# A change to a kernel

A Trainium2 kernel in Tile for eight cores. Each change is traced through the code before it is run; then its result is given, and at the end why.

## The inputs

From the reference program:

~~~python
kernel_name = 'mk_vit_tower_d1_tok_img256_r4_f80869'
~~~

The reference program's inputs, by name, type and shape, before any split over the cores:

~~~text
x: bfloat16 [16, 1, 224, 224]
L0_tok_W: bfloat16 [64, 64]
L0_tok_b: bfloat16 [64]
L0_attn_W_ih: bfloat16 [64, 64]
L0_attn_W_hh: bfloat16 [64, 64]
L0_attn_b_ih: bfloat16 [64]
L0_attn_b_hh: bfloat16 [64]
L0_ffn_gate_w: bfloat16 [64, 16]
L0_ffn_gate_b: bfloat16 [16]
L0_ffn_w1: bfloat16 [16, 64, 128]
L0_ffn_b1: bfloat16 [16, 128]
L0_ffn_w2: bfloat16 [16, 128, 64]
L0_ffn_b2: bfloat16 [16, 64]
L0_ffn_gamma: bfloat16 [64]
L0_ffn_beta: bfloat16 [64]
~~~

## The kernel

This version passes the check below.

~~~python
from contextlib import ExitStack
import ml_dtypes
import numpy as np
import concourse.bass as bass
from concourse import mybir
F32 = mybir.dt.float32
BF16 = mybir.dt.bfloat16
F16 = mybir.dt.float16
ACTF = mybir.ActivationFunctionType
ALU = mybir.AluOpType
PSUM = bass.MemoryType.PSUM
T, E = 16, 16
CH = [(0, 4), (4, 4), (8, 4), (12, 4)]
EPS = 1e-5
def input_shard_spec():
    return {"x": (None, None, ("core_a", "core_b"), "hbm")}
def _constants():
    q = np.zeros((64, 64), np.float64)
    for m in range(63):
        q[m, : m + 1] = 1.0
        q[m, m + 1] = -(m + 1)
        q[m] /= np.sqrt((m + 1) * (m + 2))
    qt = q.T
    c = np.zeros((128, 6, 128), np.float64)
    c[:64, 0, :64] = qt
    c[:64, 0, 64:] = qt
    c[64, 0, 63] = 1.0
    c[64, 0, 127] = 1.0
    c[:, 1, :] = np.eye(128)
    for j in range(2):
        s = slice(64 * j, 64 * j + 64)
        c[64 * j : 64 * j + 63, 2, j] = 1.0 / 64
        c[64 * j : 64 * j + 64, 2, 2 + j] = 1.0 / 64
        c[s, 3, s] = qt
        c[s, 4, s] = q
        c[s, 5, :64] = np.eye(64)
        c[s, 5, 64:] = np.eye(64)
    return c.reshape(128, 768).astype(np.float16)
def _selectors():
    c = np.zeros((68, 17, 128), np.float16)
    for j in range(2):
        for e in range(17):
            c[17 * j + e, e, 64 * j : 64 * j + 63] = 1.0
            c[34 + 17 * j + e, e, 64 * j + 63] = 1.0
    return c.reshape(68, 17 * 128)
def kernel(tc, ins, outs):
    with tc.manual_schedule():
        _body(tc, ins, outs)
def _body(tc, ins, outs):
    nc = tc.nc
    out = outs[0]
    PE, ACT, DVE, POOL, SP = nc.tensor, nc.scalar, nc.vector, nc.gpsimd, nc.sync
    cdram = nc.inline_tensor(_constants(), name="kconst")
    sdram = nc.inline_tensor(_selectors(), name="ksel")
    idram = nc.inline_tensor(np.eye(128).astype(ml_dtypes.bfloat16), name="kident")
    plan = []
    def at(t, fn, *a, **k):
        plan.append((t, len(plan), lambda: fn(*a, **k)))
    def run():
        for _, _, fn in sorted(plan, key=lambda p: p[:2]):
            fn()
    with ExitStack() as ctx:
        pool = ctx.enter_context(tc.tile_pool(name="sb", bufs=1))
        wk = ctx.enter_context(tc.tile_pool(name="wk", bufs=2))
        ps = ctx.enter_context(tc.tile_pool(name="ps", bufs=1, space=PSUM))
        dp = ctx.enter_context(tc.tile_pool(name="dp", bufs=1, space=bass.MemoryType.DRAM))
        def sb(shape, dt, name):
            return pool.tile(shape, dt, name=name)
        def bank(name, tag, shape=(128, 512), dt=F32):
            return ps.tile(list(shape), dt, name=name, tag=tag, bufs=4 if tag == "z" else 1)
        def mm(o, lhsT, rhs, start, stop):
            PE.matmul(o, lhsT=lhsT, rhs=rhs, start=start, stop=stop, skip_group_check=True)
        def mm1(o, lhsT, rhs):
            PE.matmul(o, lhsT=lhsT, rhs=rhs, start=True, stop=True)
        xin = sb([112, 8, 112], BF16, "xin")
        identb = sb([128, 128], BF16, "identb")
        cstA = sb([128, 3, 128], F16, "cstA")
        cstB = sb([128, 3, 128], F16, "cstB")
        sel = sb([68, 17, 128], F16, "sel")
        W = sb([64, 2, 64], BF16, "W")
        Wih = sb([64, 64], BF16, "Wih")
        Whh = sb([64, 2, 64], BF16, "Whh")
        bcol = sb([65, 1], BF16, "bcol")
        bhc = sb([128, 1], BF16, "bhc")
        boc = sb([128, 1], BF16, "boc")
        gamb = sb([128, 1], BF16, "gamb")
        w1r = sb([65, 16, 128], BF16, "w1r")
        gwr = sb([64, 16], BF16, "gwr")
        gbr = sb([98, 16], BF16, "gbr")
        w2r = sb([128, 16, 64], BF16, "w2r")
        b2r = sb([128, 2, 64], BF16, "b2r")
        def two(name):
            return ins[name][:, :].unsqueeze(1).broadcast_to([64, 2, 64])
        def col(name):
            return ins[name][:].unsqueeze(1)
        dum = sb([1, 2], F32, "dum")
        nhalf = sb([98, 4], F32, "nhalf")
        WqB = sb([128, 128], F16, "WqB")
        WTB = sb([128, 128], BF16, "WTB")
        WhhB = sb([128, 128], BF16, "WhhB")
        WihB = sb([128, 128], F16, "WihB")
        gqB = sb([128, 32], F16, "gqB")
        GG = [sb([98, 2, 128], F16, f"GG{k}") for k in range(2)]
        c3 = cdram[:, :].rearrange("p (s c) -> p s c", s=6)
        SP.dma_start(out=xin[:], in_=ins["x"][:, 0].rearrange("t (i p) w -> (t i) p w", p=8))
        ACT.dma_start(out=cstA[:], in_=c3[:, 0:3])
        DVE.memset(dum[:, 0:1], 0.0)
        ACT.activation(out=dum[:, 1:2], in_=dum[:, 0:1], func=ACTF.Tanh)
        SP.dma_start(out=W[:], in_=two("L0_tok_W"))
        for t_ in (WqB, WihB, WhhB, WTB, gqB, b2r):
            DVE.memset(t_[:], 0.0)
        DVE.memset(bcol[64:65, :], 1.0)
        POOL.dma_start(out=bcol[0:64, :], in_=col("L0_tok_b"))
        SP.dma_start(out=Wih[:], in_=ins["L0_attn_W_ih"][:, :])
        SP.dma_start(out=Whh[:], in_=two("L0_attn_W_hh"))
        POOL.dma_start(out=bhc[0:64, :], in_=col("L0_attn_b_ih"))
        POOL.dma_start(out=bhc[64:128, :], in_=col("L0_attn_b_hh"))
        SP.dma_start(out=cstB[:], in_=c3[:, 3:6])
        SP.dma_start(out=w2r[:], in_=ins["L0_ffn_w2"].rearrange("e f h -> f e h"))
        SP.dma_start(out=w1r[0:64], in_=ins["L0_ffn_w1"].rearrange("e h f -> h e f"))
        SP.dma_start(out=w1r[64:65], in_=ins["L0_ffn_b1"][:, :].unsqueeze(0))
        SP.dma_start(out=gwr[:], in_=ins["L0_ffn_gate_w"][:, :])
        SP.dma_start(out=gbr[:], in_=ins["L0_ffn_gate_b"][:].unsqueeze(0).broadcast_to([98, 16]))
        SP.dma_start(out=sel[:], in_=sdram[:, :].rearrange("p (s c) -> p s c", s=17))
        SP.dma_start(out=b2r[34:50, 0, :], in_=ins["L0_ffn_b2"][:, :])
        SP.dma_start(out=b2r[51:67, 1, :], in_=ins["L0_ffn_b2"][:, :])
        for j in (0, 64):
            SP.dma_start(out=gamb[j : j + 64, :], in_=col("L0_ffn_gamma"))
        SP.dma_start(out=boc[0:64, :], in_=col("L0_ffn_beta"))
        SP.dma_start(out=boc[64:128, :], in_=col("L0_tok_b"))
        SP.dma_start(out=identb[:], in_=idram[:, :])
        POOL.memset(nhalf[:], -0.5)
        for k in range(2):
            POOL.memset(GG[k][:], 0.0)
            POOL.memset(GG[k][:, :, 50:51], 1.0)
            POOL.memset(GG[k][:, :, 67:68], 1.0)
        C1, IDH = cstA[:, 0, :], cstA[:, 1, :]
        V12, V3 = cstA[:, 2, 0:2], cstA[:, 2, 2:4]
        QTB, QB, DUP = cstB[:, 0, :], cstB[:, 1, :], cstB[:, 2, :]
        Wd = W[:].rearrange("d a k -> d (a k)")
        Whd = Whh[:].rearrange("d a k -> d (a k)")
        def blk(dst, src, w=64, e1=DVE.tensor_copy, e2=DVE.tensor_copy):
            e1(out=dst[0:64, 0:w], in_=src[0:64])
            e2(out=dst[64:128, w : 2 * w], in_=src[64:128])
        xp = sb([112, 7, 2, 8, 8], BF16, "xp")
        xT = sb([128, T, 7, 7], BF16, "xT")
        ihT = sb([64, 64], BF16, "ihT")
        S = {}
        def xp_copy(a, cp):
            cp(
                out=xp[:, :, a],
                in_=xin[:].rearrange("n p (j a q) -> n j a p q", a=2, q=8)[:, :, a],
            )
        def wq():
            S["wq"] = bank("wq", "y0")
            mm1(S["wq"][:, 0:64], Wd, C1[0:64, 0:64])
            blk(WqB, S["wq"][:, 0:64])
        def transposes(h):
            j0, j1 = ((0, 4), (4, 7))[h]
            S["xt", h] = bank(f"xt{h}", "z", (128, 4, 112))
            for j in range(j0, j1):
                mm1(
                    S["xt", h][:, j - j0, :], xp[:, j].rearrange("n a p q -> n (a p q)"),
                    IDH[0:112, 0:112],
                )
        def xT_copy(h, t0, t1, cp):
            j0, j1 = ((0, 4), (4, 7))[h]
            src = S["xt", h][:, 0 : j1 - j0, 7 * t0 : 7 * t1]
            cp(
                out=xT[:, t0:t1, :, j0:j1].rearrange("k t i j -> k (t i) j"),
                in_=src.rearrange("k j n -> k n j"),
            )
        def wih_a():
            S["wi"] = bank("wi", "y1")
            mm1(S["wi"][0:64, 0:64], Wih[:], IDH[0:64, 0:64])
            ACT.copy(out=ihT[:], in_=S["wi"][0:64, 0:64])
        def wih_b():
            S["wh"] = bank("wh", "y0")
            mm1(S["wh"][:, 0:64], C1[0:64, :], ihT[:])
            mm1(S["wh"][:, 64:128], Whd, IDH[0:64, 0:64])
            blk(WihB, S["wh"][:, 0:64])
            blk(WhhB, S["wh"][:, 64:128])
        def xTs(t0, n):
            return xT[:, t0 : t0 + n].rearrange("k t i j -> k (t i j)")
        at(2.8, wq)
        at(2.81, xp_copy, 0, DVE.tensor_copy)
        at(2.82, xp_copy, 1, ACT.copy)
        at(3.2, transposes, 0)
        at(3.5, transposes, 1)
        at(3.6, xT_copy, 0, 0, 4, DVE.tensor_copy)
        at(3.7, xT_copy, 1, 0, 4, ACT.copy)
        at(4.2, xT_copy, 0, 4, 16, DVE.tensor_copy)
        at(4.3, xT_copy, 1, 4, 16, ACT.copy)
        at(4.5, wih_a)
        at(5.0, wih_b)
        def var_mm(sq, var_w, v_ps, n):
            for k in range(n):
                mm1(v_ps[:, 2 * k : 2 * k + 2], sq[:, 98 * k : 98 * k + 98], var_w)
        def eps_add(v_ps, n, name):
            vs = wk.tile([98, 2 * n], F32, name=f"vs{name}", tag=f"vs{n}")
            DVE.tensor_scalar(out=vs[:], in0=v_ps, scalar1=EPS, scalar2=None, op0=ALU.add)
            return vs
        def rsqrt(vs, n, name, dt):
            rs = wk.tile([98, 2 * n], dt, name=f"rs{name}", tag=f"rs{n}{dt}")
            POOL.tensor_tensor(out=rs[:], in0=vs[:], in1=nhalf[:, 0 : 2 * n], op=ALU.pow)
            return rs
        def spread(rs, b_ps, n):
            for k in range(n):
                for j in range(2):
                    mm1(
                        b_ps[64 * j : 64 * j + 64, 98 * k : 98 * k + 98],
                        rs[:, 2 * k + j : 2 * k + j + 1].broadcast_to([98, 64]), IDH[0:98, 0:98],
                    )
        u1 = [sb([128, 196], F16, f"u1_{g}") for g in range(4)]
        def bias_q(o, n):
            return (o, C1[0:65, :], bcol[:].broadcast_to([65, n]))
        def ln1(g, t):
            def h_mm():
                S["h", g] = bank(f"h{g}", "z", (128, 196))
                mm(*bias_q(S["h", g][:], 196), True, False)
                mm(S["h", g][:], WqB[:], xTs(4 * g, 4), False, True)
            def square():
                S["sq", g] = wk.tile([128, 196], BF16, name=f"sqa{g}", tag="sq")
                ACT.activation(out=S["sq", g][:], in_=S["h", g][:], func=ACTF.Square)
            def v1_copy():
                S["v1", g] = wk.tile([128, 196], F32, name=f"v1_{g}", tag=f"v1_{g}", bufs=1)
                DVE.tensor_copy(out=S["v1", g][:], in_=S["h", g][:])
            def var():
                S["vb", g] = bank(f"vb{g}", "m")
                var_mm(S["sq", g], V12, S["vb", g][0:98, 0:4], 2)
            def eps():
                S["vs", g] = eps_add(S["vb", g][0:98, 0:4], 2, f"a{g}")
            def pw():
                S["rs", g] = rsqrt(S["vs", g], 2, f"a{g}", F16)
            def spr():
                S["sp", g] = bank(f"sp{g}", "z", (128, 196))
                spread(S["rs", g], S["sp", g], 2)
            def mul():
                DVE.tensor_tensor(out=u1[g][:], in0=S["v1", g][:], in1=S["sp", g][:], op=ALU.mult)
            def x_part():
                if g % 2 == 0:
                    S["rnn", g // 2] = bank(f"rnn{g // 2}", "r", (128, 8, 49))
                    mm(
                        S["rnn", g // 2][:].rearrange("k t n -> k (t n)"), DUP,
                        bhc[:].broadcast_to([128, 392]), True, False,
                    )
                dst = S["rnn", g // 2][:, 4 * (g % 2) : 4 * (g % 2) + 4].rearrange("k t n -> k (t n)")
                mm(dst, WihB[:], u1[g][:], False, False)
            at(t, h_mm)
            at(t + 0.35, square)
            at(t + 0.4, v1_copy)
            at(t + 0.7, var)
            at(t + 0.95, eps)
            at(t + 1.15, pw)
            at(t + 2.3, spr)
            at(t + 2.65, mul)
            return x_part
        T_LN = 4.1
        T_R = 7.3
        SR = 0.52
        xpart = [ln1(g, T_LN + 1.05 * g) for g in range(4)]
        for g in range(4):
            at(max(T_LN + 1.05 * g + 3.05, T_R + 8 * SR * (g // 2) - 0.25), xpart[g])
        R = [sb([128, n, 49], F16, f"R{c}") for c, (t0, n) in enumerate(CH)]
        where = [(c, t - t0) for c, (t0, n) in enumerate(CH) for t in range(t0, t0 + n)]
        def rnn_step(t):
            dst = S["rnn", t // 8][:, t % 8, :]
            if t:
                c, tl = where[t - 1]
                mm(dst, WhhB[:], R[c][:, tl, :], False, True)
            c, tl = where[t]
            ACT.activation(out=R[c][:, tl, :], in_=dst, func=ACTF.Tanh)
        for t in range(T):
            at(T_R + SR * t, rnn_step, t)
        w1q = sb([128, 16, 128], F16, "w1q")
        gbf = sb([98, 4, 16], F32, "gbf")
        w2c = sb([128, 16, 64], BF16, "w2c")
        b2c = sb([128, 2, 64], F32, "b2c")
        b2h = sb([128, 128], F16, "b2h")
        gamf = sb([128, 1], F32, "gamf")
        def w1_prep(k):
            p_ = bank(f"w1p{k}", "z")
            mm1(p_[:], C1[0:65, :], w1r[:, 4 * k : 4 * k + 4, :].rearrange("h e f -> h (e f)"))
            DVE.tensor_scalar(
                out=w1q[:, 4 * k : 4 * k + 4, :].rearrange("h e f -> h (e f)"), in0=p_[:],
                scalar1=0.5, scalar2=None, op0=ALU.mult,
            )
        def gq_prep():
            p_ = bank("gqp", "y1")
            mm1(p_[:, 0:16], C1[0:64, :], gwr[:])
            blk(gqB, p_[:, 0:16], 16)
            POOL.tensor_copy(out=gbf[:], in_=gbr[:].unsqueeze(1).broadcast_to([98, 4, 16]))
        def center(dst, src, n, name):
            s_ = sb([128, n], F32, f"cs{name}")
            DVE.reduce_sum(out=s_[:], in_=src, axis=mybir.AxisListType.X)
            POOL.tensor_scalar(out=s_[:], in0=s_[:], scalar1=1.0 / 64, scalar2=None, op0=ALU.mult)
            POOL.tensor_tensor(
                out=dst, in0=src, in1=s_[:].unsqueeze(2).broadcast_to([128, n, 64]), op=ALU.subtract
            )
        def w2_prep():
            center(w2c[:], w2r[:], 16, "w2")
        def b2_prep():
            center(b2c[:], b2r[:], 2, "b2")
            POOL.tensor_scalar(
                out=b2h[:], in0=b2c[:].rearrange("k a h -> k (a h)"), scalar1=0.5, scalar2=None,
                op0=ALU.mult,
            )
            POOL.tensor_copy(out=gamf[:], in_=gamb[:])
        def wt_prep():
            p_ = bank("wtp", "y0")
            mm1(p_[:, 0:64], Wd, IDH[0:64, 0:64])
            blk(WTB, p_[:, 0:64])
        at(T_R + 0.3, gq_prep)
        for k in range(4):
            at(T_R + 0.5 + 0.7 * k, w1_prep, k)
        at(T_R + 3.4, w2_prep)
        at(T_R + 6.0, b2_prep)
        at(T_R + 5.0, wt_prep)
        v16 = [sb([128, 49 * n], F16, f"v16_{c}") for c, (t0, n) in enumerate(CH)]
        gT = [sb([128, 49 * n], F16, f"gT{c}") for c, (t0, n) in enumerate(CH)]
        gB, gdr = {}, {}
        for c, (t0, n) in enumerate(CH):
            if c:
                gB[c] = sb([128, 17, 49 * n], F16, f"gB{c}")
                gdr[c] = dp.tile([68, 49 * n], F16, name=f"gdr{c}")
        def gate(c, t):
            t0, n = CH[c]
            cw, nk = 49 * n, n // 2
            G = 2 * nk
            L = {}
            gg = GG[c % 2]
            sc = gg[:, 0:nk, 0:34].rearrange("n k (a e) -> n k a e", a=2)
            gp = gg[:, 0:nk, 34:68].rearrange("n k (a e) -> n k a e", a=2)
            def q_mm():
                L["q"] = bank(f"q{c}", "y1" if c == 1 else "m")
                L["qp"], L["vp"] = L["q"][:, 0:cw], L["q"][0:98, 200 : 200 + G]
                mm(*bias_q(L["qp"], cw), True, False)
                mm(L["qp"], WqB[:], xTs(t0, n), False, False)
                mm(L["qp"], QTB, R[c][:].rearrange("k t n -> k (t n)"), False, True)
            def v_copy():
                DVE.tensor_copy(out=v16[c][:], in_=L["qp"])
            def square():
                L["sq"] = wk.tile([128, cw], BF16, name=f"sqb{c}", tag="sqb")
                DVE.tensor_tensor(out=L["sq"][:], in0=v16[c][:], in1=v16[c][:], op=ALU.mult)
            def var():
                for k in range(nk):
                    mm1(
                        L["q"][0:98, 256 + 32 * k : 288 + 32 * k], v16[c][:, 98 * k : 98 * k + 98],
                        gqB[:],
                    )
                var_mm(L["sq"], V12, L["vp"], nk)
            def eps():
                L["vs"] = eps_add(L["vp"], nk, f"b{c}")
            def pw():
                L["rs"] = rsqrt(L["vs"], nk, f"b{c}", F32)
                L["rs4"] = L["rs"][:].rearrange("n (k a) -> n k a", k=nk)
            def rs_col():
                POOL.tensor_copy(out=sc[:, :, :, 16], in_=L["rs4"])
            def scale():
                L["lr"] = wk.tile([98, G, 16], F32, name=f"lr{c}", tag="lr")
                DVE.tensor_tensor(
                    out=L["lr"][:],
                    in0=L["q"][0:98, 256 : 256 + 16 * G].rearrange("n (g e) -> n g e", g=G),
                    in1=L["rs"][:].unsqueeze(2).broadcast_to([98, G, 16]), op=ALU.mult,
                )
            def bias():
                L["lg"] = wk.tile([98, G, 16], F32, name=f"lg{c}", tag="lg")
                DVE.tensor_tensor(out=L["lg"][:], in0=L["lr"][:], in1=gbf[:, 0:G], op=ALU.add)
            def top():
                L["mx"] = wk.tile([98, G, 8], F32, name=f"mx{c}", tag="mx")
                for k in range(G):
                    DVE.max(out=L["mx"][:, k, :], in_=L["lg"][:, k, :])
            def mean():
                L["sm"] = wk.tile([98, G], F32, name=f"sm{c}", tag="sm")
                DVE.tensor_tensor(
                    out=L["sm"][:], in0=L["mx"][:, :, 0], in1=L["mx"][:, :, 1], op=ALU.add
                )
            def mask():
                L["mk"] = wk.tile([98, G, 16], F32, name=f"mk{c}", tag="mk")
                DVE.tensor_tensor(
                    out=L["mk"][:], in0=L["lg"][:],
                    in1=L["mx"][:, :, 1:2].broadcast_to([98, G, 16]), op=ALU.is_ge,
                )
            def diff():
                L["dl"] = wk.tile([98, G, 16], F32, name=f"dl{c}", tag="dl")
                DVE.scalar_tensor_tensor(
                    out=L["dl"][:], in0=L["sm"][:].unsqueeze(2).broadcast_to([98, G, 16]),
                    scalar=-0.5, in1=L["lg"][:], op0=ALU.mult, op1=ALU.add,
                )
            def tanh():
                L["th"] = wk.tile([98, G, 16], F32, name=f"th{c}", tag="th")
                ACT.activation(out=L["th"][:], in_=L["dl"][:], func=ACTF.Tanh)
            def plain():
                for a in range(2):
                    DVE.scalar_tensor_tensor(
                        out=gp[:, :, a, 0:16],
                        in0=L["th"][:].rearrange("n (k a) e -> n k a e", a=2)[:, :, a, :],
                        scalar=1.0, in1=L["mk"][:].rearrange("n (k a) e -> n k a e", a=2)[:, :, a, :],
                        op0=ALU.add, op1=ALU.mult,
                    )
            def scaled():
                DVE.tensor_tensor(
                    out=sc[:, :, :, 0:16], in0=gp[:, :, :, 0:16],
                    in1=L["rs4"].unsqueeze(3).broadcast_to([98, nk, 2, 16]), op=ALU.mult,
                )
            def trans():
                L["t"] = bank(f"t{c}", "m", (128, cw))
                for k in range(nk):
                    mm1(L["t"][:, 98 * k : 98 * k + 98], gg[:, k, :], IDH[0:98, 0:98])
            def g_copy():
                ACT.copy(out=gT[c][:], in_=L["t"][:])
            def put():
                SP.dma_start(out=gdr[c][:], in_=gT[c][0:68, :])
            def get(j):
                for r0, r1, d0, d1 in ((17 * j, 17 * j + 17, 0, 63), (34 + 17 * j, 51 + 17 * j, 63, 64)):
                    SP.dma_start(
                        out=gB[c][64 * j + d0 : 64 * j + d1].rearrange("p e n -> p (e n)"),
                        in_=gdr[c][r0:r1, :].rearrange("e n -> (e n)").unsqueeze(0)
                        .broadcast_to([d1 - d0, 17 * cw]),
                    )
            for dt, fn in (
                (0.27, q_mm), (0.65, v_copy), (1.0, square), (1.25, var), (1.45, eps), (1.65, pw),
                (2.8, rs_col), (2.75, scale), (3.0, bias), (3.2, top), (3.6, mean), (3.7, mask),
                (3.85, diff), (4.05, tanh), (4.35, plain), (4.65, scaled), (4.9, trans), (5.25, g_copy),
            ):
                at(t + dt, fn)
            if c:
                at(t + 5.6, put)
                at(t + 7.6, get, 0)
                at(t + 7.65, get, 1)
        def moe(c, t, P, tx):
            t0, n = CH[c]
            cw = 49 * n
            ge = 392 // cw
            NG = 16 // ge
            L = {}
            def xs_alloc():
                L["xs"] = wk.tile([128, 17, cw], F16, name=f"xs{c}", tag=f"xs{n}")
            def xs_psum(e0, ne):
                b_ = bank(f"gb{c}_{e0}", "z", (128, ge, cw))
                for e in range(ne):
                    mm1(b_[:, e], sel[:, e0 + e, :], gT[c][0:68, :])
                DVE.tensor_tensor(
                    out=L["xs"][:, e0 : e0 + ne, :],
                    in0=v16[c][:].unsqueeze(1).broadcast_to([128, ne, cw]), in1=b_[:, 0:ne], op=ALU.mult,
                )
            def xs_sbuf(e0, ne):
                DVE.tensor_tensor(
                    out=L["xs"][:, e0 : e0 + ne, :],
                    in0=v16[c][:].unsqueeze(1).broadcast_to([128, ne, cw]),
                    in1=gB[c][:, e0 : e0 + ne, :], op=ALU.mult,
                )
            def first(p):
                if p == 0:
                    L["y"] = [bank(f"y{c}_{r}", f"y{r}", (128, cw)) for r in range(2)]
                L["z", p] = [bank(f"z{c}_{p}_{j}", "z", (128, ge, cw)) for j in range(2)]
                for el in range(ge):
                    e = ge * p + el
                    for j in range(2):
                        for f in range(2):
                            mm(
                                L["z", p][j][64 * f : 64 * f + 64, el],
                                w1q[64 * j : 64 * j + 64, e, 64 * f : 64 * f + 64],
                                L["xs"][64 * j : 64 * j + 64, e, :], True, True,
                            )
            def evac(p, j):
                h_ = wk.tile([128, ge * cw], BF16, name=f"h{c}_{p}_{j}", tag="h", bufs=8)
                L["h", p, j] = h_
                hd = h_[:].rearrange("f (e n) -> f e n", e=ge)
                if j == 1 and p % 2 == 1:
                    DVE.tensor_relu(out=hd, in_=L["z", p][j][:])
                else:
                    ACT.activation(out=hd, in_=L["z", p][j][:], func=ACTF.Relu)
            def second(p):
                for el in range(ge):
                    e = ge * p + el
                    for j in range(2):
                        for r in range(2):
                            mm(
                                L["y"][r][64 * j : 64 * j + 64, :],
                                w2c[64 * r : 64 * r + 64, e, :],
                                L["h", p, j][64 * r : 64 * r + 64, el * cw : (el + 1) * cw],
                                e == 0, e == 15 and r == 1,
                            )
            def rest():
                mm(L["y"][0][:], b2h[:], gT[c][:], False, False)
                mm(L["y"][0][:], QB, L["xs"][:, 16, :], False, True)
            if c == 0:
                at(tx, xs_alloc)
                for p in range(NG):
                    at(tx + max(0, p - 1) * P, xs_psum, ge * p, ge)
                at(tx + NG * P, xs_psum, 16, 1)
            else:
                at(tx, xs_alloc)
                for p in range(NG):
                    ne = ge if p < NG - 1 else ge + 1
                    at(tx + (p + 0.5) * P, xs_sbuf, ge * p, ne)
            for p in range(NG):
                at(t + p * P, first, p)
                at(t + p * P + 0.4, evac, p, 0)
                at(t + p * P + 0.41, evac, p, 1)
                at(t + (p + 2) * P + 0.05, second, p)
            at(t + (NG + 1) * P + 0.1, rest)
            return L
        mine = [sb([98, n // 2, 128], BF16, f"mine{c}") for c, (t0, n) in enumerate(CH)]
        recv = [[sb([14, 8, 896], BF16, f"recv{c}_{k}") for k in range(n // 2)] for c, (t0, n) in enumerate(CH)]
        def finish(c, t, M, cc):
            t0, n = CH[c]
            cw, nk = 49 * n, n // 2
            L = {}
            def res():
                L["b"] = bank(f"ob{c}", "r")
                L["hr"], L["vp"] = L["b"][:, 256 : 256 + cw], L["b"][0:98, 200 : 200 + 2 * nk]
                mm(L["hr"], DUP, boc[:].broadcast_to([128, cw]), True, False)
                mm(L["hr"], WTB[:], xTs(t0, n), False, False)
                mm(L["hr"], IDH, R[c][:].rearrange("k t n -> k (t n)"), False, True)
            def half():
                L["y1"] = wk.tile([128, cw], F32, name=f"y1_{c}", tag="y1")
                ACT.copy(out=L["y1"][:], in_=M["y"][1][:])
            def total():
                L["yy"] = wk.tile([128, cw], F32, name=f"yy{c}", tag="yy")
                DVE.tensor_tensor(out=L["yy"][:], in0=L["y1"][:], in1=M["y"][0][:], op=ALU.add)
            def square():
                L["sq"] = wk.tile([128, cw], BF16, name=f"sqc{c}", tag="sqc")
                ACT.activation(out=L["sq"][:], in_=L["yy"][:], func=ACTF.Square)
            def var():
                var_mm(L["sq"], V3, L["vp"], nk)
            def eps():
                L["vs"] = eps_add(L["vp"], nk, f"c{c}")
            def pw():
                L["rs"] = rsqrt(L["vs"], nk, f"c{c}", F16)
            def spr():
                spread(L["rs"], L["b"][:, 0:cw], nk)
            def norm():
                L["t1"] = wk.tile([128, cw], F32, name=f"t1{c}", tag="t1")
                DVE.scalar_tensor_tensor(
                    out=L["t1"][:], in0=L["yy"][:], scalar=gamf[:, 0:1], in1=L["b"][:, 0:cw],
                    op0=ALU.mult, op1=ALU.mult,
                )
            def add():
                L["o"] = wk.tile([128, cw], BF16, name=f"o{c}", tag="o")
                DVE.tensor_tensor(out=L["o"][:], in0=L["t1"][:], in1=L["hr"], op=ALU.add)
            def trans():
                L["op"] = bank(f"op{c}", "r", (98, nk, 128), BF16)
                for k in range(nk):
                    PE.transpose(L["op"][:, k, :], L["o"][:, 98 * k : 98 * k + 98], identb[:])
            def m_copy():
                ACT.copy(out=mine[c][:], in_=L["op"][:])
            def send():
                L["inc"] = 0
                for k in range(nk):
                    L["inc"] += cc.remote_dma_broadcast_einops(
                        recv[c][k][:], mine[c][:, k, :], remote_sem=cc.sems[c],
                        repeat="R (p j) f -> S p R (j f)", sizes={"j": 7},
                    )
            def store():
                cc.wait_inc(cc.sems[c], L["inc"], acquire=[r[:] for r in recv[c]])
                for k in range(nk):
                    for tl in range(2):
                        (SP, ACT)[tl].dma_start(
                            out=out[t0 + 2 * k + tl].rearrange("(a i b j) d -> i a (b j d)", a=4, i=7, b=2),
                            in_=recv[c][k][7 * tl : 7 * tl + 7].rearrange("i (a b) f -> i a (b f)", a=4),
                        )
            for dt, fn in (
                (-0.5, res), (0.0, half), (0.35, total), (0.75, square), (1.1, var), (1.35, eps),
                (1.5, pw), (2.6, spr), (2.95, norm), (3.3, add), (3.6, trans), (3.95, m_copy),
                (4.3, send), (6.5, store),
            ):
                at(t + dt, fn)
        with tc.collective(
            replica_groups=[list(range(8))], shared_outs=[r[:] for rc in recv for r in rc], sems=len(CH)
        ) as cc:
            P = 0.72
            tm = 0
            for c, (t0, n) in enumerate(CH):
                tg = max(T_R + SR * (t0 + n - 1), (0, 0, 16.4, 21.8)[c])
                gate(c, tg)
                ready = tg + 6.3 if c == 0 else tg + 11.2
                tm = max(ready, tm)
                NG = 16 // (392 // (49 * n))
                M = moe(c, tm, P, tm - 0.9 if c == 0 else max(tm - NG * P * 0.75, tg + 10.5))
                finish(c, tm + (NG + 2.3) * P, M, cc)
                tm += NG * P
            run()
~~~

## The check

Each version is built for the chip and then run in the instruction-level simulator with its race detector on. The run must end, and the outputs must be finite and agree with the reference within bounds. A version can fail by a data race, a semaphore race, a deadlock, NaN or inf, wrong values, a read of memory that it has not written, or a refusal by the build. The simulator fills memory that was never written with NaN and refuses most reads of bytes that still belong to an earlier tile. Tile gives a tile its slot at its first write; tiles of one tag take their slots in the order in which the code first writes them, while other ready work may be reordered; a deadlock over slots is found when the kernel is built.

## Change 1, to the kernel above

~~~diff
--- before.py
+++ after.py
@@ -115,10 +115,10 @@
         SP.dma_start(out=Whh[:], in_=two("L0_attn_W_hh"))
         POOL.dma_start(out=bhc[0:64, :], in_=col("L0_attn_b_ih"))
         POOL.dma_start(out=bhc[64:128, :], in_=col("L0_attn_b_hh"))
+        SP.dma_start(out=w1r[0:64], in_=ins["L0_ffn_w1"].rearrange("e h f -> h e f"))
+        SP.dma_start(out=w1r[64:65], in_=ins["L0_ffn_b1"][:, :].unsqueeze(0))
         SP.dma_start(out=cstB[:], in_=c3[:, 3:6])
         SP.dma_start(out=w2r[:], in_=ins["L0_ffn_w2"].rearrange("e f h -> f e h"))
-        SP.dma_start(out=w1r[0:64], in_=ins["L0_ffn_w1"].rearrange("e h f -> h e f"))
-        SP.dma_start(out=w1r[64:65], in_=ins["L0_ffn_b1"][:, :].unsqueeze(0))
         SP.dma_start(out=gwr[:], in_=ins["L0_ffn_gate_w"][:, :])
         SP.dma_start(out=gbr[:], in_=ins["L0_ffn_gate_b"][:].unsqueeze(0).broadcast_to([98, 16]))
         SP.dma_start(out=sel[:], in_=sdram[:, :].rearrange("p (s c) -> p s c", s=17))
@@ -175,24 +175,24 @@
             mm1(S["wi"][0:64, 0:64], Wih[:], IDH[0:64, 0:64])
             ACT.copy(out=ihT[:], in_=S["wi"][0:64, 0:64])
         def wih_b():
-            S["wh"] = bank("wh", "y0")
+            S["wh"] = bank("wh", "y1")
             mm1(S["wh"][:, 0:64], C1[0:64, :], ihT[:])
             mm1(S["wh"][:, 64:128], Whd, IDH[0:64, 0:64])
             blk(WihB, S["wh"][:, 0:64])
             blk(WhhB, S["wh"][:, 64:128])
         def xTs(t0, n):
             return xT[:, t0 : t0 + n].rearrange("k t i j -> k (t i j)")
-        at(2.8, wq)
         at(2.81, xp_copy, 0, DVE.tensor_copy)
-        at(2.82, xp_copy, 1, ACT.copy)
-        at(3.2, transposes, 0)
-        at(3.5, transposes, 1)
-        at(3.6, xT_copy, 0, 0, 4, DVE.tensor_copy)
-        at(3.7, xT_copy, 1, 0, 4, ACT.copy)
-        at(4.2, xT_copy, 0, 4, 16, DVE.tensor_copy)
+        at(2.82, xp_copy, 1, DVE.tensor_copy)
+        at(2.9, wq)
+        at(3.3, transposes, 0)
+        at(3.6, transposes, 1)
+        at(3.9, xT_copy, 0, 0, 4, DVE.tensor_copy)
+        at(4.1, xT_copy, 1, 0, 4, ACT.copy)
+        at(4.15, xT_copy, 0, 4, 16, DVE.tensor_copy)
         at(4.3, xT_copy, 1, 4, 16, ACT.copy)
-        at(4.5, wih_a)
-        at(5.0, wih_b)
+        at(4.35, wih_a)
+        at(5.5, wih_b)
         def var_mm(sq, var_w, v_ps, n):
             for k in range(n):
                 mm1(v_ps[:, 2 * k : 2 * k + 2], sq[:, 98 * k : 98 * k + 98], var_w)
@@ -214,7 +214,7 @@
         u1 = [sb([128, 196], F16, f"u1_{g}") for g in range(4)]
         def bias_q(o, n):
             return (o, C1[0:65, :], bcol[:].broadcast_to([65, n]))
-        def ln1(g, t):
+        def ln1(g):
             def h_mm():
                 S["h", g] = bank(f"h{g}", "z", (128, 196))
                 mm(*bias_q(S["h", g][:], 196), True, False)
@@ -239,28 +239,26 @@
                 DVE.tensor_tensor(out=u1[g][:], in0=S["v1", g][:], in1=S["sp", g][:], op=ALU.mult)
             def x_part():
                 if g % 2 == 0:
-                    S["rnn", g // 2] = bank(f"rnn{g // 2}", "r", (128, 8, 49))
+                    S["rnn", g // 2] = bank(f"rnn{g // 2}", ("r", "y0")[g // 2], (128, 8, 49))
                     mm(
                         S["rnn", g // 2][:].rearrange("k t n -> k (t n)"), DUP,
                         bhc[:].broadcast_to([128, 392]), True, False,
                     )
                 dst = S["rnn", g // 2][:, 4 * (g % 2) : 4 * (g % 2) + 4].rearrange("k t n -> k (t n)")
                 mm(dst, WihB[:], u1[g][:], False, False)
-            at(t, h_mm)
-            at(t + 0.35, square)
-            at(t + 0.4, v1_copy)
-            at(t + 0.7, var)
-            at(t + 0.95, eps)
-            at(t + 1.15, pw)
-            at(t + 2.3, spr)
-            at(t + 2.65, mul)
-            return x_part
-        T_LN = 4.1
-        T_R = 7.3
-        SR = 0.52
-        xpart = [ln1(g, T_LN + 1.05 * g) for g in range(4)]
+            at((4.43, 4.65, 5.6, 5.75)[g], h_mm)
+            at((4.78, 5.0, 5.95, 6.3)[g], square)
+            at((5.03, 6.05, 7.5, 7.85)[g], v1_copy)
+            at((5.13, 5.3, 6.3, 6.65)[g], var)
+            at((5.42, 5.6, 6.6, 7.55)[g], eps)
+            at((5.62, 6.61, 7.6, 8.6)[g], pw)
+            at((6.75, 7.72, 8.75, 9.75)[g], spr)
+            at((7.2, 8.2, 9.2, 10.2)[g], mul)
+            at((7.6, 8.6, 9.6, 10.6)[g], x_part)
+        T_R = 7.95
+        SR = 0.5
         for g in range(4):
-            at(max(T_LN + 1.05 * g + 3.05, T_R + 8 * SR * (g // 2) - 0.25), xpart[g])
+            ln1(g)
         R = [sb([128, n, 49], F16, f"R{c}") for c, (t0, n) in enumerate(CH)]
         where = [(c, t - t0) for c, (t0, n) in enumerate(CH) for t in range(t0, t0 + n)]
         def rnn_step(t):
@@ -281,10 +279,11 @@
         def w1_prep(k):
             p_ = bank(f"w1p{k}", "z")
             mm1(p_[:], C1[0:65, :], w1r[:, 4 * k : 4 * k + 4, :].rearrange("h e f -> h (e f)"))
-            DVE.tensor_scalar(
-                out=w1q[:, 4 * k : 4 * k + 4, :].rearrange("h e f -> h (e f)"), in0=p_[:],
-                scalar1=0.5, scalar2=None, op0=ALU.mult,
-            )
+            w1d = w1q[:, 4 * k : 4 * k + 4, :].rearrange("h e f -> h (e f)")
+            if k % 2:
+                DVE.tensor_scalar(out=w1d, in0=p_[:], scalar1=0.5, scalar2=None, op0=ALU.mult)
+            else:
+                ACT.mul(out=w1d, in_=p_[:], mul=0.5)
         def gq_prep():
             p_ = bank("gqp", "y1")
             mm1(p_[:, 0:16], C1[0:64, :], gwr[:])
@@ -307,15 +306,15 @@
             )
             POOL.tensor_copy(out=gamf[:], in_=gamb[:])
         def wt_prep():
-            p_ = bank("wtp", "y0")
+            p_ = bank("wtp", "z")
             mm1(p_[:, 0:64], Wd, IDH[0:64, 0:64])
             blk(WTB, p_[:, 0:64])
-        at(T_R + 0.3, gq_prep)
         for k in range(4):
-            at(T_R + 0.5 + 0.7 * k, w1_prep, k)
-        at(T_R + 3.4, w2_prep)
-        at(T_R + 6.0, b2_prep)
-        at(T_R + 5.0, wt_prep)
+            at((5.95, 6.4, 7.1, 8.1)[k], w1_prep, k)
+        at(8.7, gq_prep)
+        at(11.05, w2_prep)
+        at(13.65, b2_prep)
+        at(14.55, wt_prep)
         v16 = [sb([128, 49 * n], F16, f"v16_{c}") for c, (t0, n) in enumerate(CH)]
         gT = [sb([128, 49 * n], F16, f"gT{c}") for c, (t0, n) in enumerate(CH)]
         gB, gdr = {}, {}
@@ -328,6 +327,7 @@
             cw, nk = 49 * n, n // 2
             G = 2 * nk
             L = {}
+            EW = DVE if c < 2 else POOL
             gg = GG[c % 2]
             sc = gg[:, 0:nk, 0:34].rearrange("n k (a e) -> n k a e", a=2)
             gp = gg[:, 0:nk, 34:68].rearrange("n k (a e) -> n k a e", a=2)
@@ -341,7 +341,7 @@
                 DVE.tensor_copy(out=v16[c][:], in_=L["qp"])
             def square():
                 L["sq"] = wk.tile([128, cw], BF16, name=f"sqb{c}", tag="sqb")
-                DVE.tensor_tensor(out=L["sq"][:], in0=v16[c][:], in1=v16[c][:], op=ALU.mult)
+                EW.tensor_tensor(out=L["sq"][:], in0=v16[c][:], in1=v16[c][:], op=ALU.mult)
             def var():
                 for k in range(nk):
                     mm1(
@@ -365,14 +365,14 @@
                 )
             def bias():
                 L["lg"] = wk.tile([98, G, 16], F32, name=f"lg{c}", tag="lg")
-                DVE.tensor_tensor(out=L["lg"][:], in0=L["lr"][:], in1=gbf[:, 0:G], op=ALU.add)
+                EW.tensor_tensor(out=L["lg"][:], in0=L["lr"][:], in1=gbf[:, 0:G], op=ALU.add)
             def top():
                 L["mx"] = wk.tile([98, G, 8], F32, name=f"mx{c}", tag="mx")
                 for k in range(G):
                     DVE.max(out=L["mx"][:, k, :], in_=L["lg"][:, k, :])
             def mean():
                 L["sm"] = wk.tile([98, G], F32, name=f"sm{c}", tag="sm")
-                DVE.tensor_tensor(
+                EW.tensor_tensor(
                     out=L["sm"][:], in0=L["mx"][:, :, 0], in1=L["mx"][:, :, 1], op=ALU.add
                 )
             def mask():
@@ -399,12 +399,12 @@
                         op0=ALU.add, op1=ALU.mult,
                     )
             def scaled():
-                DVE.tensor_tensor(
+                EW.tensor_tensor(
                     out=sc[:, :, :, 0:16], in0=gp[:, :, :, 0:16],
                     in1=L["rs4"].unsqueeze(3).broadcast_to([98, nk, 2, 16]), op=ALU.mult,
                 )
             def trans():
-                L["t"] = bank(f"t{c}", "m", (128, cw))
+                L["t"] = bank(f"t{c}", "r" if c in (1, 2) else "m", (128, cw))
                 for k in range(nk):
                     mm1(L["t"][:, 98 * k : 98 * k + 98], gg[:, k, :], IDH[0:98, 0:98])
             def g_copy():
@@ -418,16 +418,17 @@
                         in_=gdr[c][r0:r1, :].rearrange("e n -> (e n)").unsqueeze(0)
                         .broadcast_to([d1 - d0, 17 * cw]),
                     )
+            slow = 1.0 if c < 2 else 1.15
             for dt, fn in (
-                (0.27, q_mm), (0.65, v_copy), (1.0, square), (1.25, var), (1.45, eps), (1.65, pw),
-                (2.8, rs_col), (2.75, scale), (3.0, bias), (3.2, top), (3.6, mean), (3.7, mask),
-                (3.85, diff), (4.05, tanh), (4.35, plain), (4.65, scaled), (4.9, trans), (5.25, g_copy),
+                (0.23, q_mm), (0.58, v_copy), (0.95, square), (1.28, var), (1.55, eps), (1.75, pw),
+                (2.84, rs_col), (2.83, scale), (3.08, bias), (3.35, top), (3.83, mean), (3.9, mask),
+                (4.04, diff), (4.3, tanh), (4.58, plain), (4.92, scaled), (5.18, trans), (5.52, g_copy),
             ):
-                at(t + dt, fn)
+                at(t + dt * slow, fn)
             if c:
-                at(t + 5.6, put)
-                at(t + 7.6, get, 0)
-                at(t + 7.65, get, 1)
+                at(t + 5.9 * slow, put)
+                at(t + 5.9 * slow + 2.0, get, 0)
+                at(t + 5.9 * slow + 2.05, get, 1)
         def moe(c, t, P, tx):
             t0, n = CH[c]
             cw = 49 * n
@@ -467,7 +468,7 @@
                 h_ = wk.tile([128, ge * cw], BF16, name=f"h{c}_{p}_{j}", tag="h", bufs=8)
                 L["h", p, j] = h_
                 hd = h_[:].rearrange("f (e n) -> f e n", e=ge)
-                if j == 1 and p % 2 == 1:
+                if c and j == 1 and p % 2 == 1:
                     DVE.tensor_relu(out=hd, in_=L["z", p][j][:])
                 else:
                     ACT.activation(out=hd, in_=L["z", p][j][:], func=ACTF.Relu)
@@ -557,28 +558,32 @@
                 cc.wait_inc(cc.sems[c], L["inc"], acquire=[r[:] for r in recv[c]])
                 for k in range(nk):
                     for tl in range(2):
-                        (SP, ACT)[tl].dma_start(
+                        (SP, ACT if t0 + n == T else SP)[tl].dma_start(
                             out=out[t0 + 2 * k + tl].rearrange("(a i b j) d -> i a (b j d)", a=4, i=7, b=2),
                             in_=recv[c][k][7 * tl : 7 * tl + 7].rearrange("i (a b) f -> i a (b f)", a=4),
                         )
+            slow = 1.0 if t0 + n == T else 1.2
             for dt, fn in (
-                (-0.5, res), (0.0, half), (0.35, total), (0.75, square), (1.1, var), (1.35, eps),
-                (1.5, pw), (2.6, spr), (2.95, norm), (3.3, add), (3.6, trans), (3.95, m_copy),
-                (4.3, send), (6.5, store),
+                (-0.2, res), (0.0, half), (0.36, total), (0.78, square), (1.2, var), (1.45, eps),
+                (1.65, pw), (2.75, spr), (3.15, norm), (3.6, add), (4.05, trans), (4.4, m_copy),
+                (4.8, send), (7.2, store),
             ):
-                at(t + dt, fn)
+                at(t + dt * slow, fn)
         with tc.collective(
             replica_groups=[list(range(8))], shared_outs=[r[:] for rc in recv for r in rc], sems=len(CH)
         ) as cc:
-            P = 0.72
-            tm = 0
+            tm = T_R + 3 * SR + 6.9
             for c, (t0, n) in enumerate(CH):
-                tg = max(T_R + SR * (t0 + n - 1), (0, 0, 16.4, 21.8)[c])
+                P = 0.86 if c == 0 else 0.75
+                tg = (T_R + 3 * SR, T_R + 7 * SR + 0.6, 15.2, 20.6)[c]
                 gate(c, tg)
-                ready = tg + 6.3 if c == 0 else tg + 11.2
-                tm = max(ready, tm)
                 NG = 16 // (392 // (49 * n))
-                M = moe(c, tm, P, tm - 0.9 if c == 0 else max(tm - NG * P * 0.75, tg + 10.5))
+                tx = tm - 0.9
+                if c:
+                    got = tg + 5.9 * (1.0 if c < 2 else 1.15) + 5.3
+                    tm = max(got + 0.6, tm)
+                    tx = max(tm - 0.75 * NG * P, got)
+                M = moe(c, tm, P, tx)
                 finish(c, tm + (NG + 2.3) * P, M, cc)
                 tm += NG * P
             run()
~~~

### Trace

1. Hunks in order.
- `w1r` loads move ahead of `cstB` and `w2r` on SP.
- `wh` moves from tag `y0` to `y1`; the setup ops get new times, and `xp_copy 1` moves to DVE.
- `ln1` takes tuple times and adds `x_part` itself; `rnn1` moves from `r` to `y0`; `T_R` 7.95, `SR` 0.5.
- `w1_prep` uses `ACT.mul` for even k; `wtp` moves to `z`; prep ops get absolute times.
- Gate: `EW` is POOL for c≥2; `t1`, `t2` move to `r`; times are stretched by `slow`.
- `evac` for c=0 is all ACT.
- Stores go on SP except the last chunk; finish times, `P`, `tg`, `tm`, `tx` change.

2. `run` sorts by time, so each engine's order follows the times. Setup: `wq` 2.9, `transposes` 3.3/3.6, copies 3.9, 4.1, 4.15, 4.3, `wih_a` 4.35, `h_mm` 4.43, 4.65, 5.6, 5.75. `h_mm` reads `WqB` (2.9) and `xT` (all by 4.3). `wih_b` at 5.5 precedes `x_part` 0 at 7.6, the first reader of `WihB`. `w1_prep` 0 at 5.95 reads `w1r`, `bcol`-free, and its DMA stands earlier. Every producer precedes its reader.

3. Tag `m`, one slot. `var` runs at 5.13 and 5.3, `eps` at 5.42 and 5.6. Can `vb1` be written before `vb0` is read? PE at 5.3 must wait for DVE's `eps` 0 at 5.42. That read needs only `var` 0, already issued, and DVE's earlier work is `v1_copy` 0 (5.03), needing `h_mm` 0. Nothing on DVE before 5.42 needs PE work after 5.3, so the stall ends. `vb2` 6.3 follows `eps` 1, `vb3` 6.65 follows `eps` 2 at 6.6, and `q0` 9.68 follows `eps` 3 at 7.55.

4. Tag `z`, four slots, is crowded. First write → last read: xt0 3.3→4.15, xt1 3.6→4.3, h0 4.43→5.03, h1 4.65→6.05, h2 5.6→7.5, h3 5.75→7.85, w1p0 5.95, w1p1 6.4, sp0 6.75→7.2, w1p2 7.1, sp1 7.72→8.2, w1p3 8.1, sp2 8.75→9.2, sp3 9.75→10.2. At 5.95 the live set is h1, h2, h3, w1p0: four. At 7.1 it is h2, h3, sp0, w1p2: four. Never five.

5. Would sp0 have to take h2's slot? In strict rotation `spr` 0 would wait for `v1_copy` 2 (7.5), which stands behind `mul` 0 (7.2) on DVE, which needs `spr` 0: a cycle. Slots, however, come from a free pool, and by 6.75 those of h1 and w1p0/w1p1 are free. The suspicion closes on the pool, not on rotation.

6. Work tiles with two slots. `sq`: 4.78, 5.0, 5.95, 6.3; reads 5.13, 5.3, 6.3, 6.65. `square` 3 ties with `var` 2 at 6.3, but reuses sq1, read at 5.3. `vs2`: 5.42, 5.6, 6.6, 7.55 against `pw` 5.62, 6.61, 7.6, 8.6; the third write needs only pw0, the fourth pw1. `rs2` F16: 5.62, 6.61, 7.6, 8.6 against `spr` 6.75, 7.72, 8.75, 9.75; the same holds.

7. Recurrence. `rnn0` in `r`: `x_part` 7.6 and 8.6, steps 7.95 to 11.45; step 4 (9.95) follows `x_part` 1. `rnn1` in `y0`: 9.6 and 10.6, step 8 at 11.95, step 15 at 15.45. The bias matmul with `start` True covers all 392 columns first; later ones have start False, so the written-bits are set when they accumulate. In its own bank `rnn1` cannot clear `rnn0`'s bits: the Trainium skill's PSUM page confines the clearing to one bank.

8. `y0`: wq, rnn1 (to 15.45), then chunk 0's y at 16.35+1.72+0.05=18.12. `y1`: wi, wh 5.5, gqp 8.7, q1 12.28 to `scale` 14.88, then 18.12. `r`: rnn0 to 11.45, t1 17.23→17.57, t2 21.16→21.55, ob0 24.97. `m`: q0 9.68→12.28, t0 14.63→14.97, q2 15.46→18.45, q3 20.86→23.85, t3 26.56. All clear.

9. Gate inputs. `tg` = 9.45, 12.05, 15.2, 20.6. `q_mm` at 9.68 follows step 3 (9.45); 12.28 follows step 7 (11.45); 15.46 follows step 11 (13.45); 20.86 follows step 15. `xs_psum` 0 at 15.45 follows `g_copy` 0 at 14.97.

10. New POOL operands: `v16`, `lr`, `gbf`, `mx`, GG and `rs4` are all SBUF; outputs too. The PSUM read in `scale` stays on DVE, so GpSimd's PSUM ban is not met. `ACT.mul` reads PSUM and writes F16 to SBUF, which is legal for ScalarE. `mean` 3.83, `diff` 4.04 and `scaled` 4.92 keep data order.

11. MoE times. c0 tm 16.35, P 0.86, end 23.23. c1: got 23.25, tm 23.85, tx 23.25; `xs_sbuf` p at 23.625+0.75p, `first` p at 23.85+0.75p. c2: got 27.285, tm 29.85. c3: got 32.685, tm 35.85. The `get` calls at 19.95, 23.985, 29.385 precede the readers. `xs4` slots: xs2 written 27.66 after `rest` 0 (24.19), xs3 33.06 after `rest` 1 (30.7). Tag `h` holds at most six of eight.

12. Do the y banks turn round? c1's `second` 0 is at 25.4; c0's `half` is 25.21 and `total` 25.64. PE stalls for DVE's `total`. DVE work between 25.4 and 25.64 needing later PE work: none; `evac` 2 is on ACT at 25.75 and fed by `first` 2 (25.35), `diff` 3 is 25.25. c2: `second` 31.4, `half` 31.575, `total` 32.007; `evac` 2 at 31.75 needs `first` 2 at 31.35, and `first` 3 is 32.1. c3: 37.4 against 37.575 and 38.007 with `first` 2 at 37.35. `res` (24.97, 31.335, 37.335) precedes each stall. No cycle.

13. `r` in finish: ob0 → `add` 29.53, op0 30.07→30.49, ob1 31.335, op1 →36.855, ob2 37.335, op2 →42.855, ob3 43.375. Each follows the last read of the tile before it.

14. Communication. Sends at 30.97, 37.34, 43.34, 48.38; stores at 33.85, 40.22, 46.22, 50.78. Each wait follows its own send, with `cc.sems[c]` and counts unaltered. No gate `put` or `get` remains behind a store on SP: the last `get` is at 29.44.

15. Weighing: the change is a rescheduling with bank moves. The riskiest access is `spr` 0's slot in `z` beside the long-lived h2 and h3; w1p0 and w1p1, released by 6.4, close it. Next is the stall of `second` 0 on `total`, closed because no work ahead of `total` needs PE work behind the stall. No fault was found; a pass is forecast, with slot deadlock the residual risk.

Verdict before the run: it passes the check (chance of passing: 85 in 100).

### Result

The version passed the check.

## Why change 1 passed

A near version deadlocked:

~~~text
concourse.bass_interp.DeadlockException: Deadlock detected!
Tile wtp_439 (needed by I-440, InstMatmult from kernel.py::74) is waiting for a slot of tag 'y1' of pool 'ps' (bufs=1); all of that tag's slots are held by q1_389.
If the tiles on a line above must be live at the same time, raise bufs= for their tag or give some of them another tag.
Core 0, ins I-441, InstTensorCopy from kernel.py::143 deadlocked waiting for instruction I-440, InstMatmult from kernel.py::74 to complete in instruction I-441
Core 0, ins I-442, InstTensorCopy from kernel.py::144 deadlocked waiting for instruction I-440, InstMatmult from kernel.py::74 to complete in instruction I-442
[cut]
~~~

From that version to this one:

~~~diff
--- before.py
+++ after.py
@@ -307,5 +307,5 @@
             POOL.tensor_copy(out=gamf[:], in_=gamb[:])
         def wt_prep():
-            p_ = bank("wtp", "y1")
+            p_ = bank("wtp", "z")
             mm1(p_[:, 0:64], Wd, IDH[0:64, 0:64])
             blk(WTB, p_[:, 0:64])
@@ -419,5 +419,5 @@
                         .broadcast_to([d1 - d0, 17 * cw]),
                     )
-            slow = 1.0 if c < 2 else 1.35
+            slow = 1.0 if c < 2 else 1.15
             for dt, fn in (
                 (0.23, q_mm), (0.58, v_copy), (0.95, square), (1.28, var), (1.55, eps), (1.75, pw),
@@ -563,7 +563,7 @@
                             in_=recv[c][k][7 * tl : 7 * tl + 7].rearrange("i (a b) f -> i a (b f)", a=4),
                         )
-            slow = 1.0 if t0 + n == T else 1.35
+            slow = 1.0 if t0 + n == T else 1.2
             for dt, fn in (
-                (-0.5, res), (0.0, half), (0.36, total), (0.78, square), (1.2, var), (1.45, eps),
+                (-0.2, res), (0.0, half), (0.36, total), (0.78, square), (1.2, var), (1.45, eps),
                 (1.65, pw), (2.75, spr), (3.15, norm), (3.6, add), (4.05, trans), (4.4, m_copy),
                 (4.8, send), (7.2, store),
@@ -576,10 +576,13 @@
             for c, (t0, n) in enumerate(CH):
                 P = 0.86 if c == 0 else 0.75
-                tg = (T_R + 3 * SR, T_R + 7 * SR + 0.6, 16.8, 21.8)[c]
+                tg = (T_R + 3 * SR, T_R + 7 * SR + 0.6, 15.2, 20.6)[c]
                 gate(c, tg)
+                NG = 16 // (392 // (49 * n))
+                tx = tm - 0.9
                 if c:
-                    tm = max(tg + (11.2 if c == 1 else 13.5), tm)
-                NG = 16 // (392 // (49 * n))
-                M = moe(c, tm, P, tm - 0.9 if c == 0 else max(tm - NG * P * 0.75, tm - 0.7 if c == 1 else 0))
+                    got = tg + 5.9 * (1.0 if c < 2 else 1.15) + 5.3
+                    tm = max(got + 0.6, tm)
+                    tx = max(tm - 0.75 * NG * P, got)
+                M = moe(c, tm, P, tx)
                 finish(c, tm + (NG + 2.3) * P, M, cc)
                 tm += NG * P
~~~

The place most easily broken is `p_ = bank("wtp", "z")`. `at(14.55, wt_prep)` falls inside the second gate's hold on the single `y1` slot. That gate starts at `T_R + 7 * SR + 0.6` = 12.05, so `q_mm` writes q1 at 12.28, and `scale` (DVE) is its last reader at 12.05 + 2.83 = 14.88.

The near version asked for `y1`. Its message says wtp_439, needed by I-440, waits for `y1`, "held by q1_389", and that copies I-441 and I-442 wait for I-440. Those are likely the two copies of `blk(WTB, p_[:, 0:64])`. They stand on DVE at 14.55, ahead of `scale`. So the matmul waits for `scale`, `scale` stands behind the copies, and the copies wait for the matmul. That part of the message is cut; the issue times in the code supply it.

The old tag `y0` would likely have stalled too (not run): rnn1 holds it until `rnn_step` 15 at 15.45, whose matmul would queue behind wtp on PE.

With `z`, the last earlier user is sp3, read by `mul` at 10.2, and the next is `xs_psum` at 15.45. All four slots are free. The rule, from the code and the message: where `tc.manual_schedule()` fixes each engine's order, a tile may wait only for a slot whose last reader does not queue behind the waiting tile's own users.

On a chip. No chip run of this version is shown, and a pass in the simulator leaves that open.

The trace in hindsight. The forecast was right. Step 8 came nearest: it printed the deciding interval, "q1 12.28 to `scale` 14.88", and correct holds for `y0`, but never placed `wt_prep` at 14.55 against them. The wtp move is listed in step 1 and then missing from the `z` list of step 4, which stops at sp3. Step 15 names sp0 as the riskiest access; that risk is closed, but the near version's run shows wtp to be a proven one. The result settles step 5's doubt, which leaned on slots coming from a free pool: with strict rotation sp0 would have waited on h2 and stuck. It also bears out step 12's stalls on `total`.

To carry over. When a reschedule moves a single-slot PSUM tile to another tag, place every user of both tags by issue time, and check that neither the holder's last read nor the work it needs queues behind the new tile's own users on the same engine.
